# A change to a kernel

A Trainium2 kernel in Tile for eight cores. Each change is traced through the code before it is run; then its result is given, and at the end why.

## The inputs

From the reference program:

~~~python
kernel_name = 'mk_decoder_postln_d1_seqx_r8_79df36'
~~~

The reference program's inputs, by name, type and shape, before any split over the cores:

~~~text
x: bfloat16 [1, 1024, 128]
ctx_1024: bfloat16 [1, 6404, 128]
L0_attn_Wu: bfloat16 [128, 128]
L0_attn_bu: bfloat16 [128]
L0_attn_Wv: bfloat16 [128, 128]
L0_attn_bv: bfloat16 [128]
L0_attn_W1: bfloat16 [64, 64]
L0_attn_b1: bfloat16 [64]
L0_attn_W2: bfloat16 [64, 64]
L0_attn_b2: bfloat16 [64]
L0_attn_W3: bfloat16 [64, 128]
L0_attn_b3: bfloat16 [128]
L0_attn_Wo: bfloat16 [128, 128]
L0_attn_bo: bfloat16 [128]
L0_xattn_ln_l_w: bfloat16 [128]
L0_xattn_ln_l_b: bfloat16 [128]
L0_xattn_ln_c_w: bfloat16 [128]
L0_xattn_ln_c_b: bfloat16 [128]
L0_xattn_Wq: bfloat16 [128, 1024]
L0_xattn_Wkv: bfloat16 [128, 2048]
L0_xattn_Wo: bfloat16 [1024, 128]
L0_xattn_bo: bfloat16 [128]
L0_ffn_Wr: bfloat16 [8, 128]
L0_ffn_We: bfloat16 [8, 128, 128]
~~~

## The kernel

This version passes the check below. Parts that the changes do not touch are left out, as marked.

~~~python
import math
import ml_dtypes
import numpy as np
import concourse.bass as bass
import concourse.tile as tile
from concourse import mybir
from concourse.kernels.custom_comms.mesh import tile_mesh_einops_device
BF = mybir.dt.bfloat16
F32 = mybir.dt.float32
ACT = mybir.ActivationFunctionType
ALU = mybir.AluOpType
AX = mybir.AxisListType
ENG = mybir.EngineType
C8 = ("core_a", "core_b", "hbm")
GROUPS = [list(range(8))]
EPS = 1e-5
CAP = 385
E11 = float(np.exp(11.0))
EM11 = float(np.exp(-11.0))
# ... lines 20 to 30 left out
def _tables():
    bf = ml_dtypes.bfloat16
    L, E = 1024, 64
    pos = np.arange(L, dtype=np.float64)[:, None]
    div = np.exp(np.arange(0, E, 2, dtype=np.float64) * -(math.log(10000.0) / E))
    pe = np.zeros((L, E))
    pe[:, 0::2] = np.sin(pos * div)
    pe[:, 1::2] = np.cos(pos * div)
    peT = pe.T.astype(np.float32)
    hi = peT.astype(bf)
    lo = (peT - hi.astype(np.float32)).astype(bf)
    pe_hl = np.concatenate([hi, lo], 0)
    th = np.pi * (2 * np.arange(128) + 1) / 256.0
    r = np.arange(128)
    t = np.arange(256)
    fwd = np.concatenate([np.cos(np.outer(r, th)), -np.sin(np.outer(r, th))], 1)
    inv = np.concatenate([np.cos(np.outer(th, t)), -np.sin(np.outer(th, t))], 1) / 128.0
    eye = np.eye(128)
    cen = eye - 1.0 / 128
    up = np.triu(np.ones((128, 128)), 1)
    sel = np.tile(np.eye(16), (8, 1))
    sel2 = np.zeros((128, 12))
    sel2[:8, 0:4] = np.tile(np.eye(4), (2, 1))
    sel2[:16, 4:12] = np.tile(np.eye(8), (2, 1))
    dec = np.exp(-0.01 * (np.arange(8)[None, :] * 128 + np.arange(128)[:, None])).astype(np.float32)
# ... lines 56 to 70 stand in the diff
        tc.sbuf_pool(name="work", bufs=1) as wp,
        tc.sbuf_pool(name="ptile", bufs=7) as pp,
        tc.sbuf_pool(name="ep", bufs=2) as ep,
        tc.psum_pool(name="psS", bufs=2) as psS,
# ... lines 75 to 77 left out
    ):
        turn = [0, False]
        def bank(dt=F32, n=512):
            turn[0] ^= 1
            t = "m" if turn[1] or turn[0] else "z"
            return psM.tile([128, n], dt, name=t, tag=t)
        def bankb():
            return bank(BF, 1024)
        def zbank():
            return psM.tile([128, 512], F32, name="z", tag="z")
        def obank():
            return psO.tile([128, 512], F32, name="oda"), psO.tile([128, 512], F32, name="odb")
        def sbank():
            return psS.tile([128, 2, 512], F32, name="S", tag="S")
        mm = nc.tensor.matmul
# ... lines 93 to 99 stand in the diff
        cxt = cp.tile([4, 128], BF, name="cxt")
        w1 = cp.tile([128, 64], BF, name="w1")
        w2 = cp.tile([128, 64], BF, name="w2")
# ... lines 103 to 112 left out
        wo2 = cp.tile([128, 128], BF, name="wo2")
        wr_n = cp.tile([8, 128], BF, name="wr_n")
        we = cp.tile([128, 8, 128], BF, name="we")
        ctx = ins["ctx_1024"][0]
        def rowload(eng, a, n, name):
            eng.dma_start(row[0:1, a : a + n], ins[name][:].unsqueeze(0))
        def colload(eng, dst, name):
            eng.dma_start(dst, ins[name][:].unsqueeze(1))
        def dup(eng, dst, name, n):
            src = ins[name][:, :] if n > 1 else ins[name][:].unsqueeze(1)
            eng.dma_start(dst, src.unsqueeze(0).to_broadcast([2, 64, n]))
# ... lines 124 to 127 left out
        nc.sync.dma_start(ca[:], ca_d[:, :])
# ... lines 129 to 134 left out
        nc.sync.dma_start(cx[:], ctx[bass.ds(pid * 768, 768), :].rearrange("(p j) d -> p j d", j=6))
        nc.sync.dma_start(wuv[:, 0:16], ins["L0_attn_Wu"][:, :])
        nc.sync.dma_start(wuv[:, 16:32], ins["L0_attn_Wv"][:, :])
        wkv_v = ins["L0_xattn_Wkv"][:, :].rearrange("d (g n) -> d g n", g=2)
# ... lines 139 to 145 stand in the diff
        colload(nc.sync, colsb[:, 1:2], "L0_xattn_ln_l_w")
        colload(nc.sync, colsb[:, 2:3], "L0_xattn_ln_l_b")
        colload(nc.sync, colsb[:, 5:6], "L0_xattn_bo")
        nc.sync.dma_start(cxe[:], ctx[6144:6400, :].rearrange("(p j) d -> p j d", j=2))
        nc.sync.dma_start(cxt[:], ctx[6400:6404, :])
# ... lines 151 to 156 stand in the diff
        cen = cb[:, 512:640]
        upm = cb[:, 640:768]
        sel = cb[:, 768:784]
        sel2 = [cb[0:8, 784:788], cb[0:16, 788:796]]
        A.preload_act_table_set("gelu_apprx_tanh_and_others")
        ones = cp.tile([128, 128], BF, name="ones")
        V.memset(ones[:], 1.0)
        w3z = cp.tile([128, 2, 16], BF, name="w3z")
        V.memset(w3z[:], 0.0)
        avg = cp.tile([128, 128], BF, name="avg")
        V.memset(avg[:], 1.0 / 128)
        epsb = cp.tile([128, 2], F32, name="epsb")
        V.memset(epsb[:, 0:1], EPS)
        V.memset(epsb[:, 1:2], EPS * EPS)
        mhalf = cp.tile([128, 16], F32, name="mhalf")
        V.memset(mhalf[:], -0.5)
        kTz = cp.tile([128, 4, 2, 128], BF, name="kTz")
        V.memset(kTz[:], 0.0)
        mone = cp.tile([128, 2], F32, name="mone")
        V.memset(mone[:], -1.0)
        econ = cp.tile([128, 2], F32, name="econ")
        V.memset(econ[:], float(np.e))
        warm = bank()
        for _ in range(6):
            mm(warm[:].rearrange("p (a b) -> p a b", a=4), ones[:], ones[:].unsqueeze(1).to_broadcast([128, 4, 128]), start=True, stop=True, skip_group_check=True)
        def prsqrt(o, i, R, n):
            nc.gpsimd.tensor_scalar(o, i, EPS, None, op0=ALU.add)
            nc.gpsimd.tensor_tensor(o, o, mhalf[0:R, 0:n], op=ALU.pow)
        def stats(srcs, mv_):
            R = mv_.shape[0]
            sts = [ep.tile([128, 6], F32, name=f"bst{j}") for j in range(len(srcs))]
            for st, src in zip(sts, srcs):
                V.bn_stats(st[0:R, :], src)
            for j, st in enumerate(sts):
                V.bn_aggr(mv_[:, j, :], st[0:R, :])
        mvs = [wp.tile([128, 2, 2], F32, name=f"mv{h}") for h in range(3)]
        crs = [wp.tile([128, 2], F32, name=f"crs{h}") for h in range(3)]
        cns = [wp.tile([128, 2, 128], BF, name=f"cn{h}") for h in range(3)]
        cTs = [cp.tile([128, 256], BF, name=f"cT{h}") for h in range(3)]
        def cstat(h):
            stats([cx[:, 2 * h + j, :] for j in range(2)], mvs[h])
            prsqrt(crs[h][:], mvs[h][:, :, 1], 128, 2)
        def cnorm(h, eng):
            for j in range(2):
                eng.tensor_scalar(cns[h][:, j, :], cx[:, 2 * h + j, :], mvs[h][:, j, 0:1], crs[h][:, j : j + 1], op0=ALU.subtract, op1=ALU.mult)
        def ctransp(h, eng=None):
            ps = bankb()
            for j in range(2):
                nc.tensor.transpose(ps[:, j * 128 : j * 128 + 128], cns[h][:, j, :], ident)
            if eng is None:
                A.activation(cTs[h][:], ps[:, 0:256], ACT.Identity, bias=cols[:, 4:5], scale=cols[:, 3:4])
# ... lines 208 to 211 left out
        def kv_unit(h, u, bk, eng, first=True):
            if u < 4:
# ... lines 214 to 217 left out
                src = bk.rearrange("p (s c) -> p s c", s=2)
            else:
# ... lines 220 to 223 left out
                src = bk.rearrange("p (s c) -> p s c", s=4)
# ... lines 225 to 290 left out
        py = bank()
# ... lines 292 to 295 left out
        for k in range(8):
            for w, src in ((0, vri), (1, vsw)):
# ... lines 298 to 301 left out
                mm(pyv[:, :, k:8, :], ident, t[:, :, 0:n, :], start=(k == 0 and w == 0), stop=(k == 7 and w == 1), skip_group_check=True)
# ... lines 303 to 307 left out
        ys = wp.tile([128, 2, 8, 16], BF, name="ys")
# ... lines 309 to 311 left out
        ps = bank()
        pc = ps[:, 0:128].rearrange("p (a c) -> p a c", a=8)
        for ri in range(2):
            mm(pc, inv[:, ri * 256 : ri * 256 + 128], ys[:, ri], start=(ri == 0), stop=False, skip_group_check=True)
        for ri in range(2):
            mm(pc[:, 1:8, :], inv[:, ri * 256 + 128 : ri * 256 + 256], ys[:, ri, 0:7, :], start=False, stop=(ri == 1), skip_group_check=True)
        yb = wp.tile([128, 8, 16], BF, name="yb")
        V.tensor_tensor(yb[:], pc, ub[:], op=ALU.mult)
        kv_unit(0, 3, kbs[3], AC)
        cstat(2)
        ysend = wp.tile([16, 1024], BF, name="ysend")
        pt = bankb()
        for tb in range(8):
            nc.tensor.transpose(pt[0:16, tb * 128 : tb * 128 + 128], yb[:, tb, :], ident)
# ... lines 326 to 329 left out
        tile_mesh_einops_device(tc, yT[:], ysend[:], repeat="R c n -> S (R c) n", replica_groups=GROUPS, stream="y")
# ... lines 331 to 336 left out
        wm = wp.tile([128, 1], F32, name="wm")
        V.tensor_reduce(wm[:], wo1[:], axis=AX.X, op=ALU.add)
        wqf = cp.tile([128, 128], BF, name="wqf")
        V.tensor_scalar(wqf[:], wq[:], cols[:, 1:2], 0.125, op0=ALU.mult, op1=ALU.mult)
        wmn = wp.tile([128, 128], BF, name="wmn")
        V.tensor_scalar(wmn[:], avg[:], wm[:], -1.0, op0=ALU.mult, op1=ALU.mult)
        ps = bank()
        mm(ps[:, 0:1], wq[:], colsb[:, 2:3], start=True, stop=True, skip_group_check=True)
        mm(ps[:, 1:2], cen, colsb[:, 0:1], start=True, stop=True, skip_group_check=True)
        mm(ps[:, 2:3], cen, colsb[:, 5:6], start=True, stop=True, skip_group_check=True)
        bcol = cp.tile([128, 3], F32, name="bcol")
        V.tensor_copy(bcol[:], ps[:, 0:3])
        V.tensor_scalar(bcol[:, 0:1], bcol[:, 0:1], 0.125, None, op0=ALU.mult)
        b_q, b_o1, b_o2 = [bcol[:, i : i + 1] for i in range(3)]
        kv_unit(1, 0, kbs[0], AC)
        kv_unit(1, 1, kbs[1], VC)
# ... lines 353 to 359 stand in the diff
            mm(dst, wo1[:], yT[:, sl], start=False, stop=False)
            mm(dst, wmn[:], yT[:, sl], start=False, stop=True)
        s0 = slice(0, 256)
        pzb, pvb = bank(), bank()
        pz, pvar = pzb[:, 0:256], pvb[:, 0:256]
        zmm(pz, s0)
        sq = ep.tile([128, 256], BF, name="sq1")
        A.activation(sq[:], pz, ACT.Square, bias=b_o1)
        zsb = ep.tile([128, 256], BF, name="zsb")
        V.tensor_scalar(zsb[:], pz, b_o1, None, op0=ALU.add)
        mm(pvar, avg[:], sq[:], start=True, stop=True)
        zt = sbank()
# ... lines 372 to 374 left out
        l2 = ep.tile([128, 256], F32, name="l2")
        A.activation(l2[:], pvar, ACT.Ln, bias=epsb[:, 1:2], scale=1.0 + EPS)
        A.activation(l2[:], l2[:], ACT.Exp, scale=-0.5)
# ... lines 378 to 386 stand in the diff
        wrT = cp.tile([128, 8], BF, name="wrT")
        vT = cp.tile([128, 128], BF, name="vT")
# ... lines 389 to 401 stand in the diff
            ctransp(2, V)
            yield 1, 350
            for u in range(8):
                kv_unit(2, u, bank()[:], VC)
                yield 1, 600
            kv_send(2)
        def rbc(ps, c, w):
            k = 0 if c == 0 else 1
            nb = 2 if c == 0 else 4
            for b in range(2):
                j = nb * w + (0 if c == 0 else 2 * (c - 1)) + b
                mm(ps[:, b * 128 : b * 128 + 128], sel2[k][:, j : j + 1].to_broadcast([8 * (k + 1), 128]), rTs[k][:], start=True, stop=True, skip_group_check=True)
        def norm1(k, chunks):
# ... lines 415 to 425 stand in the diff
                mm(ps[:, b : b + 1], sqr[:, 128 * b : 128 * b + 128], avg[:, 0:1], start=True, stop=True, skip_group_check=True)
            rr = wp.tile([128, 8], F32, name="rr")
            V.tensor_scalar(rr[:, 0:nb], ps[:, 0:nb], 1.0 + EPS, EPS * EPS, op0=ALU.mult, op1=ALU.add)
            V.tensor_scalar(rr[:, nb : 2 * nb], ps[:, 0:nb], EPS, None, op0=ALU.add)
            nc.gpsimd.tensor_tensor(rr[:, 0 : 2 * nb], rr[:, 0 : 2 * nb], mhalf[:, 0 : 2 * nb], op=ALU.pow)
            yield 3, 150
            rhl = wp.tile([128, 16], BF, name="rhl")
            V.tensor_copy(rhl[:, 0 : 2 * nb], rr[:, 0 : 2 * nb])
            V.tensor_tensor(rhl[:, 2 * nb : 4 * nb], rr[:, 0 : 2 * nb], rhl[:, 0 : 2 * nb], op=ALU.subtract)
            yield 1, 200
            ps = bankb()
            nc.tensor.transpose(ps[0 : 4 * nb, 0:128], rhl[:, 0 : 4 * nb], ident)
            V.tensor_copy(rTs[k][:], ps[0 : 4 * nb, 0:128])
            yield 1, 130
        def latq(c):
# ... lines 441 to 447 stand in the diff
            V.tensor_scalar(qT[:, 256 + 256 * c : 512 + 256 * c], ps[:, 0:256], b_q, None, op0=ALU.add)
            yield 1, 400
        def tails(k):
            ps = bank()
            pst = ps[:].rearrange("k (h q) -> k h q", h=2)
            for h in range(2):
                for p in (2 * k, 2 * k + 1):
                    mm(pst[:, h, :], kTz[:, p, h, :], qT[:, 256 * p : 256 * p + 256], start=(p == 2 * k), stop=(p == 2 * k + 1), skip_group_check=True)
            yield 1, 0
            A.activation(Pts[k][:], pst, ACT.Exp)
            V.tensor_scalar(Pts[k][:], Pts[k][:], E11, EM11, op0=ALU.min, op1=ALU.max)
            yield 1, 200
        def bg_first():
            mve = wp.tile([128, 2, 2], F32, name="mve")
            mvt = wp.tile([4, 1, 2], F32, name="mvt")
            stats([cxe[:, j, :] for j in range(2)], mve)
            stats([cxt[:]], mvt)
            rse = wp.tile([128, 2], F32, name="rse")
            prsqrt(rse[:], mve[:, :, 1], 128, 2)
            rst = wp.tile([4, 1], F32, name="rst")
            prsqrt(rst[:], mvt[:, :, 1], 4, 1)
            V.memset(we[:, 0, 0:2], 0.0)
            nc.sync.dma_start(we[:], ins["L0_ffn_We"][:, :, :].rearrange("e d f -> d e f"))
            yield 1, 850
            yield from norm1(0, [0])
            cne = wp.tile([128, 2, 128], BF, name="cne")
            for j in range(2):
                V.tensor_scalar(cne[:, j, :], cxe[:, j, :], mve[:, j, 0:1], rse[:, j : j + 1], op0=ALU.subtract, op1=ALU.mult)
            cnt = wp.tile([4, 128], BF, name="cnt")
            V.tensor_scalar(cnt[:], cxt[:], mvt[:, 0, 0:1], rst[:], op0=ALU.subtract, op1=ALU.mult)
            yield 1, 450
            psb = bankb()
            for j in range(2):
                nc.tensor.transpose(psb[:, 128 * j : 128 * j + 128], cne[:, j, :], ident)
            nc.tensor.transpose(psb[:, 256:260], cnt[:], ca[0:4, 0:4])
            nc.tensor.transpose(psb[:, 264:272], wr_n[:], ca[0:8, 0:8])
            cTe = wp.tile([128, 260], BF, name="cTe")
            V.tensor_scalar(cTe[:], psb[:, 0:260], cols[:, 3:4], cols[:, 4:5], op0=ALU.mult, op1=ALU.add)
            V.tensor_copy(wrT[:], psb[:, 264:272])
            yield 1, 450
            ps = bank()
            mm(ps[:, 0:260], wkvo[:, 0, :], cTe[:], start=True, stop=True, skip_group_check=True)
            V.tensor_copy(kE[:], ps[:, 0:256])
            for p in range(4):
                for h in range(2):
                    hs = slice(64 * h, 64 * h + 64)
                    V.tensor_copy(kTz[hs, p, h, 32 * p : 32 * p + 4], ps[hs, 256:260])
            yield 1, 850
            ps = bank()
            for j in range(2):
                mm(ps[:, 128 * j : 128 * j + 128], cTe[:, 128 * j : 128 * j + 128], wkvo[:, 1, :], start=True, stop=True, skip_group_check=True)
            for p in range(4):
                mm(ps[32 * p : 32 * p + 4, 256:384], cTe[:, 256:260], wkvo[:, 1, :], start=True, stop=True, skip_group_check=True)
# ... lines 501 to 506 left out
            ps = bank()
            mm(ps[:, 0:8], cen, wrT[:], start=True, stop=True)
            V.tensor_copy(rhsX[:, 0:128], ident)
            V.tensor_copy(rhsX[:, 128:136], wrT[:])
            V.tensor_copy(rhsA[:, 0:128], cen)
            V.tensor_copy(rhsA[:, 128:136], ps[:, 0:8])
            V.tensor_tensor(wrl[:], ps[:, 0:8], rhsA[:, 128:136], op=ALU.subtract)
            yield 1, 450
            yield from norm1(1, [1, 2])
# ... lines 516 to 700 stand in the diff
            h, t = divmod(s, 16)
            r, j = divmod(t, 2)
            return kvR[h][:, r, 128 * j : 128 * j + 128], kvR[h][:, r, 256 + 128 * j : 384 + 128 * j]
        def qk(i):
            p, b = divmod(i, 25)
            S = psS.tile([128, 2, 2, NQ], F32, name="S", tag="S")
            for j in range(2):
                kt = ktile(b * 2 + j)[0]
                for c in range(2):
                    for h in range(2):
                        hs = slice(64 * h, 64 * h + 64)
                        mm(S[64 * c : 64 * c + 64, h, j, :], kt[hs, 64 * c : 64 * c + 64], qT[hs, p * NQ : p * NQ + NQ], start=True, stop=True, skip_group_check=True)
            return S
        ods = {0: None}
        def av(i):
            p, b = divmod(i, 25)
# ... lines 717 to 719 left out
            for j in range(2):
                s = b * 2 + j
                vt = ktile(s)[1]
                for oi in range(2):
                    for rh in range(2):
                        rs_ = slice(64 * rh, 64 * rh + 64)
                        for h in range(2):
                            w = vt[rs_, 64 * h : 64 * h + 64] if oi == 0 else ones[rs_, 0:64]
                            mm(od[rh][64 * h : 64 * h + 64, oi, :], w, P[rs_, h, j, :], start=(s == 0 and oi == 0), stop=(s == 49 and rh == 1), skip_group_check=True)
            if b == 24:
                ts = slice(32 * p, 32 * p + 4)
                for oi in range(2):
                    for h in range(2):
                        w = vT[ts, 64 * h : 64 * h + 64] if oi == 0 else ones[ts, 0:64]
                        mm(od[0][64 * h : 64 * h + 64, oi, :], w, Pts[p // 2][ts, h, :], start=False, stop=True, skip_group_check=True)
        def evac(p):
            od = ods[p]
            o1 = ep.tile([128, 2, NQ], F32, name="o1")
            os = ep.tile([128, 2, NQ], F32, name="os")
            if p < 3:
                V.tensor_copy(o1[:], od[1])
                V.tensor_tensor(os[:], od[0], o1[:], op=ALU.add)
                return os
            ld = ep.tile([128, NQ], F32, name="ld")
            A.copy(o1[:, 1], od[1][:, 1])
            V.tensor_copy(o1[:, 0], od[1][:, 0])
            V.tensor_tensor(os[:, 1], od[0][:, 1], o1[:, 1], op=ALU.add)
            V.tensor_tensor(os[:, 0], od[0][:, 0], o1[:, 0], op=ALU.add)
            A.activation(ld[:], os[:, 1, :], ACT.Ln)
            A.activation(ld[:], ld[:], ACT.Exp, scale=-1.0)
            return os[:, 0, :], ld
# ... lines 751 to 757 stand in the diff
        def av_next():
            k = pending.pop(0)
            av(k)
            if k % 25 == 24:
                p = k // 25
                return p, evac(p)
            return None
        def work(i):
            credit[0] = min(credit[0] + 620, 900)
            for b in list(bgs):
                while credit[0] > 0 and b[1] <= i:
                    try:
                        w, c = next(b[0])
                        b[1] = i + w
# ... lines 772 to 777 stand in the diff
            A.activation(P[:], Ss.pop(i)[:], ACT.Exp)
            V.tensor_scalar(P[:], P[:], E11, EM11, op0=ALU.min, op1=ALU.max)
            Ps[i] = P
# ... lines 781 to 783 left out
            if i >= LAG:
                pending.append(i - LAG)
            if hold:
                hold = False
            else:
                for _ in range(2):
# ... lines 790 to 805 stand in the diff
~~~

## The check

Each version is built for the chip and then run in the instruction-level simulator with its race detector on. The run must end, and the outputs must be finite and agree with the reference within bounds. A version can fail by a data race, a semaphore race, a deadlock, NaN or inf, wrong values, a read of memory that it has not written, or a refusal by the build. The simulator fills memory that was never written with NaN and refuses most reads of bytes that still belong to an earlier tile. Tile gives a tile its slot at its first write; tiles of one tag take their slots in the order in which the code first writes them, while other ready work may be reordered; a deadlock over slots is found when the kernel is built.

## Change 1, to the kernel above

~~~diff
--- before.py
+++ after.py
@@ -56,15 +56,20 @@
     dhi = dec.astype(bf)
     dlo = (dec - dhi.astype(np.float32)).astype(bf)
     ca = np.concatenate([eye, fwd, dhi, dlo], 1).astype(np.float32).astype(bf)
-    cb = np.concatenate([inv, cen, up, sel, sel2], 1).astype(np.float32).astype(bf)
-    return pe_hl, ca, cb
+    tp, tt = np.divmod(np.arange(128), 32)
+    lowp = (tp[:, None] < tp[None, :]) * 1.0
+    same = (tp[:, None] == tp[None, :]) * 1.0
+    lowt = same * (tt[:, None] < tt[None, :])
+    cb = np.concatenate([inv, cen, up, sel, sel2, lowp, same, lowt], 1).astype(np.float32).astype(bf)
+    return pe_hl, ca, cb, np.tril(np.ones((8, 8)), -1).astype(np.float32).astype(bf)
 def kernel(tc, ins, outs):
     nc = tc.nc
     out = outs[0]
-    pe_np, ca_np, cb_np = _tables()
+    pe_np, ca_np, cb_np, lt_np = _tables()
     pe_d = nc.inline_tensor(pe_np, name="tab_pe")
     ca_d = nc.inline_tensor(ca_np, name="tab_ca")
     cb_d = nc.inline_tensor(cb_np, name="tab_cb")
+    lt_d = nc.inline_tensor(lt_np, name="tab_lt")
     pid = nc.partition_id()
     with (
         tc.sbuf_pool(name="const", bufs=1) as cp,
@@ -93,7 +98,8 @@
         V, A = nc.vector, nc.scalar
         pe = cp.tile([128, 1024], BF, name="pe")
         ca = cp.tile([128, 400], BF, name="ca")
-        cb = cp.tile([128, 796], BF, name="cb")
+        cb = cp.tile([128, 1180], BF, name="cb")
+        lt = cp.tile([128, 8], BF, name="lt")
         x_nat = cp.tile([128, 8, 128], BF, name="x_nat")
         cx = cp.tile([128, 6, 128], BF, name="cx")
         cxe = cp.tile([128, 2, 128], BF, name="cxe")
@@ -139,7 +145,7 @@
         colload(nc.sync, colsb[:, 3:4], "L0_xattn_ln_c_w")
         colload(nc.sync, colsb[:, 4:5], "L0_xattn_ln_c_b")
         nc.sync.dma_start(wkv[:], wkv_v)
-        nc.sync.dma_start(cb[:], cb_d[:, :])
+        nc.sync.dma_start(cb[:, 0:796], cb_d[:, 0:796])
         nc.sync.dma_start(wo1[:], ins["L0_attn_Wo"][:, :])
         nc.sync.dma_start(wq[:], ins["L0_xattn_Wq"][:, :])
         colload(nc.sync, colsb[:, 0:1], "L0_attn_bo")
@@ -151,6 +157,8 @@
         nc.sync.dma_start(wkvo[:], wkv_v[:, :, bass.ds(pid * 128, 128)])
         nc.sync.dma_start(wo2[:], ins["L0_xattn_Wo"][:, :])
         nc.sync.dma_start(wr_n[:], ins["L0_ffn_Wr"][:, :])
+        nc.sync.dma_start(cb[:, 796:1180], cb_d[:, 796:1180])
+        nc.sync.dma_start(lt[:], lt_d[bass.ds(pid, 1), :].to_broadcast([128, 8]))
         ident = ca[:, 0:128]
         fwd = ca[:, 128:384]
         inv = cb[:, 0:512]
@@ -353,7 +361,7 @@
         kv_unit(1, 2, kbs[2], AC)
         kv_unit(1, 3, kbs[3], VC)
         cnorm(2, V)
-        x1 = cp.tile([128, 1024], F32, name="x1")
+        zs = cp.tile([128, 1024], F32, name="zs")
         qT = cp.tile([128, 1024], BF, name="qT")
         def zmm(dst, sl):
             mm(dst, cen, xT[:, sl], start=True, stop=False)
@@ -378,9 +386,6 @@
         qf = ep.tile([128, 256], F32, name="qf")
         V.tensor_tensor(qf[:], zt[:, 0, 0:256], l2[:], op=ALU.mult)
         V.tensor_scalar(qT[:, s0], qf[:], b_q, None, op0=ALU.add)
-        l1 = ep.tile([128, 256], F32, name="l1")
-        A.activation(l1[:], pvar, ACT.Ln, bias=epsb[:, 0:1])
-        A.activation(l1[:], l1[:], ACT.Exp, scale=-0.5)
         for u, bk, eng in ((4, oda[:], AC), (5, odb[:], VC), (6, kvb_[:, 0, :], AC)):
             kv_unit(1, u, bk, eng, False)
         turn[1] = True
@@ -389,13 +394,19 @@
         Pts = [cp.tile([128, 2, 256], BF, name=f"Pt{k}") for k in range(2)]
         kE = cp.tile([128, 256], BF, name="kE")
         vE = cp.tile([128, 2, 128], BF, name="vE")
-        zs = cp.tile([128, 768], F32, name="zs")
         rTs = [cp.tile([8 * (k + 1), 128], BF, name=f"rT{k}") for k in range(2)]
         rhsX = cp.tile([128, 136], BF, name="rhsX")
         rhsA = cp.tile([128, 136], BF, name="rhsA")
         wrl = cp.tile([128, 8], BF, name="wrl")
+        zown = cp.tile([128, 3, 32], F32, name="zown")
+        xho = cp.tile([128, 96], BF, name="xho")
+        xlo = cp.tile([128, 96], BF, name="xlo")
+        xh3 = cp.tile([128, 256], BF, name="xh3")
+        xl3 = cp.tile([128, 256], BF, name="xl3")
+        RS = cp.tile([128, 8, 3, 32], BF, name="RS")
+        Mall = cp.tile([96, 8, 8], BF, name="Mall")
         def bg_kv():
-            V.scalar_tensor_tensor(x1[:, s0], pz, b_o1, l1[:], op0=ALU.add, op1=ALU.mult)
+            V.tensor_scalar(zs[:, s0], pz, b_o1, None, op0=ALU.add)
             kv_unit(1, 7, bank()[:], VC)
             kv_send(1)
             yield 1, 900
@@ -415,11 +426,11 @@
             nb = 2 * len(chunks)
             sqr = wp.tile([128, 512], BF, name="sqr")
             for n, c in enumerate(chunks):
-                cs = slice(256 * c, 256 * c + 256)
                 ps = bank()
                 zmm(ps[:, 0:256], slice(256 + 256 * c, 512 + 256 * c))
-                V.tensor_scalar(zs[:, cs], ps[:, 0:256], b_o1, None, op0=ALU.add)
-                V.tensor_tensor(sqr[:, 256 * n : 256 * n + 256], zs[:, cs], zs[:, cs], op=ALU.mult)
+                zc_ = zs[:, 256 + 256 * c : 512 + 256 * c]
+                V.tensor_scalar(zc_, ps[:, 0:256], b_o1, None, op0=ALU.add)
+                V.tensor_tensor(sqr[:, 256 * n : 256 * n + 256], zc_, zc_, op=ALU.mult)
                 yield 1, 730
             ps = bank()
             for b in range(nb):
@@ -441,7 +452,7 @@
             ps = bank()
             rbc(ps, c, 0)
             latr = wp.tile([128, 256], BF, name="latr")
-            V.tensor_tensor(latr[:], zs[:, 256 * c : 256 * c + 256], ps[:, 0:256], op=ALU.mult)
+            V.tensor_tensor(latr[:], zs[:, 256 + 256 * c : 512 + 256 * c], ps[:, 0:256], op=ALU.mult)
             yield 1, 340
             ps = bank()
             mm(ps[:, 0:256], wqf[:], latr[:], start=True, stop=True)
@@ -516,185 +527,234 @@
             yield from latq(1)
             yield from latq(2)
             yield from tails(1)
-        masks = cp.tile([128, 8, 8], BF, name="masks")
+            nc.sync.dma_start(zown[:], zs[:].rearrange("c (p s t) -> c p s t", p=4, s=8)[:, 0:3, bass.ds(pid, 1), :].rearrange("c p s t -> c p (s t)"))
+            yield 4, 0
+            zo = zown[:].rearrange("c p t -> c (p t)")
+            sqo = wp.tile([128, 96], BF, name="sqo")
+            V.tensor_tensor(sqo[:], zo, zo, op=ALU.mult)
+            yield 1, 170
+            ps = bank()
+            mm(ps[:, 0:96], avg[:], sqo[:], start=True, stop=True)
+            lo = wp.tile([128, 96], F32, name="lo")
+            yield 1, 0
+            A.activation(lo[:], ps[:, 0:96], ACT.Ln, bias=epsb[:, 0:1])
+            yield 1, 0
+            A.activation(lo[:], lo[:], ACT.Exp, scale=-0.5)
+            yield 1, 0
+            V.tensor_tensor(lo[:], lo[:], zo, op=ALU.mult)
+            V.tensor_scalar(xho[:], lo[:], b_o2, None, op0=ALU.add)
+            V.scalar_tensor_tensor(xlo[:], lo[:], b_o2, xho[:], op0=ALU.add, op1=ALU.subtract)
+            yield 1, 600
+            ps = bank()
+            rbc(ps, 2, 1)
+            x1 = wp.tile([128, 256], F32, name="x1")
+            V.tensor_tensor(x1[:], zs[:, 768:1024], ps[:, 0:256], op=ALU.mult)
+            yield 1, 340
+            V.tensor_scalar(xh3[:], x1[:], b_o2, None, op0=ALU.add)
+            yield 1, 250
+            V.scalar_tensor_tensor(xl3[:], x1[:], b_o2, xh3[:], op0=ALU.add, op1=ALU.subtract)
+            yield 1, 400
+        mask3 = cp.tile([128, 2, 8], BF, name="mask3")
         NQ = 256
-        zbusy = [False]
-        def epilogue(p, os, last):
-            G = V if last else nc.gpsimd
-            qs = slice(p * NQ, p * NQ + NQ)
+        def einops(o, i, **kw):
+            tile_mesh_einops_device(tc, o, i, replica_groups=GROUPS, stream="e", **kw)
+        def proj(p, os):
             on = ep.tile([128, NQ], BF, name="on")
-            if not last:
-                ld = ep.tile([128, NQ], F32, name="ld")
-                yield 1, 0
-                A.activation(ld[:], os[:, 1, :], ACT.Ln)
-                yield 1, 0
-                A.activation(ld[:], ld[:], ACT.Exp, scale=-1.0)
-                yield 1, 0
-                V.tensor_tensor(on[:], os[:, 0, :], ld[:], op=ALU.mult)
-            else:
-                V.tensor_tensor(on[:], os[0][:], os[1][:], op=ALU.mult)
+            ld = ep.tile([128, NQ], F32, name="ld")
+            yield 1, 0
+            A.activation(ld[:], os[:, 1, :], ACT.Ln)
+            yield 1, 0
+            A.activation(ld[:], ld[:], ACT.Exp, scale=-1.0)
+            yield 1, 0
+            V.tensor_tensor(on[:], os[:, 0, :], ld[:], op=ALU.mult)
             yield 1, 340
             ps = bank()
             mm(ps[:, 0:NQ], wo2[:], on[:], start=True, stop=True)
             pout = ep.tile([128, NQ], BF, name="pout")
-            if last:
-                A.copy(pout[:, 0:128], ps[:, 0:128])
-                V.tensor_copy(pout[:, 128:256], ps[:, 128:256])
-            else:
-                V.tensor_copy(pout[:], ps[:, 0:NQ])
+            V.tensor_copy(pout[:], ps[:, 0:NQ])
+            einops(RS[:, :, p, :], pout[:], rearrange="R c (S n) -> S c R n")
+            yield 1, 340
+        def route(E, T, n, lg, mk, mk1, dm, rsd, eb):
+            m8 = ep.tile([T, n, 8], F32, name=f"m8{n}")
+            lgv = lg[:, :, 0:8]
+            E.tensor_scalar(eb, lg[:, :, 8], EPS, EPS * EPS, op0=ALU.mult, op1=ALU.add)
+            for i in range(n):
+                V.max(m8[:, i, :], lgv[:, i, :])
+            V.tensor_tensor(mk, lgv, m8[:, :, 1:2].to_broadcast([T, n, 8]), op=ALU.is_ge)
+            E.tensor_tensor(dm, m8[:, :, 1], m8[:, :, 0], op=ALU.subtract)
+            V.tensor_tensor(mk1, lgv, m8[:, :, 0:1].to_broadcast([T, n, 8]), op=ALU.is_ge)
+            E.tensor_tensor(dm, dm, rsd, op=ALU.mult)
+        def weights(E, T, n, wt, kp, mk1, dm, t1, u1):
+            E.tensor_tensor(wt, mk1, u1.unsqueeze(2).to_broadcast([T, n, 8]), op=ALU.mult)
+            E.tensor_tensor(kp, kp, t1.unsqueeze(2).to_broadcast([T, n, 8]), op=ALU.mult)
+            E.tensor_tensor(wt, wt, dm.unsqueeze(2).to_broadcast([T, n, 8]), op=ALU.add)
+            E.tensor_tensor(wt, wt, kp, op=ALU.mult)
+        def ffn_own():
+            G, T = nc.gpsimd, 96
+            ps = bank()
+            mm(ps[:, 0:T], ident, xho[:], start=True, stop=False)
+            mm(ps[:, 0:T], ident, xlo[:], start=False, stop=False)
+            for r in range(8):
+                mm(ps[:, 0:T], cen, RS[:, r, :, :].rearrange("c p t -> c (p t)"), start=False, stop=(r == 7))
+            zh = wp.tile([128, T], BF, name="zho")
+            zl = wp.tile([128, T], BF, name="zlo")
+            sq = wp.tile([128, T], BF, name="sqo2")
+            V.tensor_copy(zh[:], ps[:, 0:T])
+            V.tensor_tensor(zl[:], ps[:, 0:T], zh[:], op=ALU.subtract)
+            V.tensor_tensor(sq[:], zh[:], zh[:], op=ALU.mult)
+            yield 1, 450
+            zb = zbank()
+            zv = zb[0:T, 0:137].rearrange("p (a f) -> p a f", a=1)
+            mm(zb[0:T, 0:136], zh[:], rhsX[:], start=True, stop=False, skip_group_check=True)
+            mm(zb[0:T, 0:136], zl[:], rhsX[:], start=False, stop=False, skip_group_check=True)
+            mm(zb[0:T, 136:137], sq[:], avg[:, 0:1], start=False, stop=True, skip_group_check=True)
+            lg = wp.tile([T, 1, 9], F32, name="lgo")
+            V.tensor_copy(lg[:], zv[:, :, 128:137])
+            rsd = wp.tile([T, 1], F32, name="rsdo")
+            eb = wp.tile([T, 1], F32, name="ebo")
+            dm = wp.tile([T, 1], F32, name="dmo")
+            mk = wp.tile([T, 1, 8], BF, name="mko")
+            mk1 = wp.tile([T, 1, 8], F32, name="mk1o")
+            prsqrt(rsd[:], lg[:, :, 8], T, 1)
+            route(G, T, 1, lg, mk[:], mk1[:], dm[:], rsd[:], eb[:])
+            einops(Mall[:].rearrange("p s e -> p (s e)"), mk[:, 0, :], repeat="R p e -> S p (R e)")
+            yield 2, 400
+            t1 = wp.tile([T, 1], F32, name="t1o")
+            u1 = wp.tile([T, 1], F32, name="u1o")
+            G.tensor_tensor(dm[:], econ[0:T, 0:1], dm[:], op=ALU.pow)
+            G.tensor_scalar(t1[:], dm[:], 1.0, None, op0=ALU.add)
+            G.tensor_scalar(u1[:], dm[:], -1.0, 1.0, op0=ALU.mult, op1=ALU.add)
+            G.tensor_tensor(t1[:], t1[:], mone[0:T, 0:1], op=ALU.pow)
+            yield 2, 0
+            ma = wp.tile([T, 2, 8], BF, name="ma")
+            ml = wp.tile([T, 8, 8], BF, name="ml")
+            V.tensor_tensor(ml[:], Mall[:], lt[0:T, :].unsqueeze(2).to_broadcast([T, 8, 8]), op=ALU.mult)
+            for k, src in ((0, Mall), (1, ml)):
+                V.tensor_reduce(ma[:, k, :], src[:].rearrange("p s e -> p e s"), axis=AX.X, op=ALU.add)
+            yield 1, 350
+            pp_ = zb[0:T, 288:296]
+            mm(pp_, cb[0:T, 796 : 796 + T], ma[:, 0, :], start=False, stop=False, skip_group_check=True)
+            mm(pp_, cb[0:T, 924 : 924 + T], ma[:, 1, :], start=False, stop=False, skip_group_check=True)
+            mm(pp_, cb[0:T, 1052 : 1052 + T], mk[:, 0, :], start=False, stop=True, skip_group_check=True)
+            kp = wp.tile([T, 1, 8], F32, name="kpo")
+            V.scalar_tensor_tensor(kp[:, 0, :], pp_, float(CAP) - 0.5, mk[:, 0, :], op0=ALU.is_lt, op1=ALU.mult)
+            wt = wp.tile([T, 1, 8], F32, name="wto")
+            weights(G, T, 1, wt[:], kp[:], mk1[:], dm[:], t1[:], u1[:])
+            yield 2, 100
+            prs = []
+            for g in range(2):
+                pr = wp.tile([T, 4, 128], BF, name=f"pro{g}")
+                ps = bank()
+                mm(ps[0:T, :], zh[:], we[:, g * 4 : g * 4 + 4, :].rearrange("d e f -> d (e f)"), start=True, stop=True)
+                V.tensor_tensor(pr[:], ps[0:T, :].rearrange("p (e f) -> p e f", e=4), wt[:, 0, 4 * g : 4 * g + 4].unsqueeze(2).to_broadcast([T, 4, 128]), op=ALU.mult)
+                prs.append(pr)
+                yield 1, 620
+            for g in range(2):
+                for e in range(4):
+                    mm(zb[0:T, 0:128], ca[0:T, 0:T], prs[g][:, e, :], start=False, stop=(g == 1 and e == 3), skip_group_check=True)
+            yield 1, 0
+            mv2 = wp.tile([T, 1, 2], F32, name="mv2o")
+            rs3 = wp.tile([T, 1], F32, name="rs3o")
+            stats([zb[0:T, 0:128]], mv2)
+            G.tensor_tensor(rs3[:], mv2[:, :, 1], eb[:], op=ALU.add)
+            G.tensor_tensor(rs3[:], rs3[:], mhalf[0:T, 0:1], op=ALU.pow)
+            yield 2, 300
+            ob = wp.tile([T, 128], BF, name="obo")
+            oall = wp.tile([T, 8, 128], BF, name="oall")
+            V.tensor_scalar(ob[:], zb[0:T, 0:128], mv2[:, 0, 0:1], rs3[:], op0=ALU.subtract, op1=ALU.mult)
+            einops(oall[:].rearrange("p s f -> p (s f)"), ob[:], repeat="R p f -> S p (R f)")
+            ov = out[0, 0:768, :].rearrange("(p s t) f -> p t s f", p=3, s=8)
+            for p in range(3):
+                nc.sync.dma_start(ov[p], oall[32 * p : 32 * p + 32, :, :])
+            yield 1, 260
+        def last_pass(os):
+            p, G = 3, V
+            qs = slice(768, 1024)
+            on = ep.tile([128, NQ], BF, name="on")
+            V.tensor_tensor(on[:], os[0][:], os[1][:], op=ALU.mult)
+            ps = bank()
+            mm(ps[:, 0:NQ], wo2[:], on[:], start=True, stop=True)
+            pout = ep.tile([128, NQ], BF, name="pout")
+            A.copy(pout[:, 0:128], ps[:, 0:128])
+            V.tensor_copy(pout[:, 128:256], ps[:, 128:256])
             rs = ep.tile([128, NQ], BF, name="rs")
-            tile_mesh_einops_device(tc, rs[:], pout[:], rearrange="R (S a) n -> S (R a) n", replica_groups=GROUPS, stream="e")
-            yield 1, 340
-            if p > 0:
-                ps = bank()
-                rbc(ps, p - 1, 1)
-                V.tensor_tensor(x1[:, qs], zs[:, qs.start - 256 : qs.stop - 256], ps[:, 0:256], op=ALU.mult)
-                yield 1, 340
-            xh = ep.tile([128, NQ], BF, name="xh")
-            xl = ep.tile([128, NQ], BF, name="xl")
-            V.tensor_scalar(xh[:], x1[:, qs], b_o2, None, op0=ALU.add)
-            yield 1, 250
-            V.scalar_tensor_tensor(xl[:], x1[:, qs], b_o2, xh[:], op0=ALU.add, op1=ALU.subtract)
-            yield 2, 400
-            ps = bank()
-            mm(ps[0:16, 0:NQ], sel, rs[:], start=True, stop=True)
-            a16 = ep.tile([16, NQ], BF, name="a16")
-            if last:
-                A.copy(a16[:, 0:128], ps[0:16, 0:128])
-                V.tensor_copy(a16[:, 128:256], ps[0:16, 128:256])
-            else:
-                V.tensor_copy(a16[:], ps[0:16, 0:NQ])
-            at = ep.tile([128, NQ], BF, name="at")
-            tile_mesh_einops_device(tc, at[:], a16[:], repeat="R c n -> S (R c) n", replica_groups=GROUPS, stream="e")
-            yield 1, 340
-            while zbusy[0]:
-                yield 1, 0
-            zbusy[0] = True
+            einops(rs[:], pout[:], rearrange="R (S a) n -> S (R a) n")
             zb = zbank()
             zv = zb[:, 0:274].rearrange("p (a f) -> p a f", a=2)
             tss = [slice(i * 128, i * 128 + 128) for i in range(2)]
             for i, ts in enumerate(tss):
-                mm(zv[:, i, 0:136], xh[:, ts], rhsX[:], start=(i == 0), stop=False, skip_group_check=True)
-                mm(zv[:, i, 0:136], xl[:, ts], rhsX[:], start=False, stop=False, skip_group_check=True)
+                mm(zv[:, i, 0:136], xh3[:, ts], rhsX[:], start=(i == 0), stop=False, skip_group_check=True)
+                mm(zv[:, i, 0:136], xl3[:, ts], rhsX[:], start=False, stop=False, skip_group_check=True)
             pp_ = zb[:, 288:304].rearrange("p (a e) -> p a e", a=2)
-            for j in range(2 * p):
-                mm(pp_, ones[:], masks[:, j : j + 1, :].to_broadcast([128, 2, 8]), start=False, stop=False, skip_group_check=True)
-            if last:
-                pzt = bank()
-                mm(pzt[:, 0:NQ], ident, xh[:], start=True, stop=False)
-                mm(pzt[:, 0:NQ], ident, xl[:], start=False, stop=False)
-            yield 3, 0
-            if not last:
-                pzt = bank()
-                mm(pzt[:, 0:NQ], ident, xh[:], start=True, stop=False)
-                mm(pzt[:, 0:NQ], ident, xl[:], start=False, stop=False)
-            mm(pzt[:, 0:NQ], cen, at[:], start=False, stop=True)
+            for r in range(8):
+                mm(pp_, ones[0:96, :], Mall[:, r : r + 1, :].to_broadcast([96, 2, 8]), start=False, stop=False, skip_group_check=True)
+            pzs = sbank()
+            pzt = pzs[:, 0, 0:NQ]
+            mm(pzt, ident, xh3[:], start=True, stop=False)
+            mm(pzt, ident, xl3[:], start=False, stop=False)
+            ps = bank()
+            mm(ps[0:16, 0:NQ], sel, rs[:], start=True, stop=True)
+            a16 = ep.tile([16, NQ], BF, name="a16")
+            A.copy(a16[:, 0:128], ps[0:16, 0:128])
+            V.tensor_copy(a16[:, 128:256], ps[0:16, 128:256])
+            at = ep.tile([128, NQ], BF, name="at")
+            einops(at[:], a16[:], repeat="R c n -> S (R c) n")
+            mm(pzt, cen, at[:], start=False, stop=True)
             for i, ts in enumerate(tss):
                 mm(zv[:, i, 0:136], at[:, ts], rhsA[:], start=False, stop=False, skip_group_check=True)
                 mm(zv[:, i, 128:136], at[:, ts], wrl[:], start=False, stop=True, skip_group_check=True)
             zh = ep.tile([128, NQ], BF, name="zh")
             sq = ep.tile([128, NQ], BF, name="sq2")
-            if last:
-                A.activation(sq[:], pzt[:, 0:NQ], ACT.Square)
-                V.tensor_copy(zh[:], pzt[:, 0:NQ])
-            else:
-                V.tensor_copy(zh[:], pzt[:, 0:NQ])
-                yield 0, 540
-                V.tensor_tensor(sq[:], zh[:], zh[:], op=ALU.mult)
-            yield 1, 200
+            A.activation(sq[:], pzt, ACT.Square)
+            V.tensor_copy(zh[:], pzt)
             for i, ts in enumerate(tss):
                 mm(zv[:, i, 136:137], sq[:, ts], avg[:, 0:1], start=False, stop=True, skip_group_check=True)
             pxs = []
-            if last:
-                for i, ts in enumerate(tss):
-                    px_ = sbank()
-                    for g in range(2):
-                        mm(px_[:, g, :], zh[:, ts], we[:, g * 4 : g * 4 + 4, :].rearrange("d e f -> d (e f)"), start=True, stop=True)
-                    pxs.append(px_[:].rearrange("p g (e f) -> p (g e) f", e=4))
+            for i, ts in enumerate(tss):
+                px_ = sbank()
+                for g in range(2):
+                    mm(px_[:, g, :], zh[:, ts], we[:, g * 4 : g * 4 + 4, :].rearrange("d e f -> d (e f)"), start=True, stop=True)
+                pxs.append(px_[:].rearrange("p g (e f) -> p (g e) f", e=4))
             lg = ep.tile([128, 2, 9], F32, name="lg")
             V.tensor_copy(lg[:], zv[:, :, 128:137])
             rsd = ep.tile([128, 2], F32, name="rsd")
             eb = ep.tile([128, 2], F32, name="eb")
-            if last:
-                A.activation(rsd[:], lg[:, :, 8], ACT.Ln, bias=epsb[:, 0:1])
-                A.activation(rsd[:], rsd[:], ACT.Exp, scale=-0.5)
-            else:
-                prsqrt(rsd[:], lg[:, :, 8], 128, 2)
-            G.tensor_scalar(eb[:], lg[:, :, 8], EPS, EPS * EPS, op0=ALU.mult, op1=ALU.add)
-            lgv = lg[:, :, 0:8]
-            m8 = ep.tile([128, 2, 8], F32, name="m8")
-            for i in range(2):
-                V.max(m8[:, i, :], lgv[:, i, :])
+            A.activation(rsd[:], lg[:, :, 8], ACT.Ln, bias=epsb[:, 0:1])
+            A.activation(rsd[:], rsd[:], ACT.Exp, scale=-0.5)
             dm = ep.tile([128, 2], F32, name="dm")
-            G.tensor_tensor(dm[:], m8[:, :, 1], m8[:, :, 0], op=ALU.subtract)
-            mk = masks[:, 2 * p : 2 * p + 2, :]
-            V.tensor_tensor(mk, lgv, m8[:, :, 1:2].to_broadcast([128, 2, 8]), op=ALU.is_ge)
-            G.tensor_tensor(dm[:], dm[:], rsd[:], op=ALU.mult)
+            mk = mask3[:]
             mk1 = ep.tile([128, 2, 8], F32, name="mk1")
-            V.tensor_tensor(mk1[:], lgv, m8[:, :, 0:1].to_broadcast([128, 2, 8]), op=ALU.is_ge)
-            if last:
-                A.activation(dm[:], dm[:], ACT.Exp)
-            else:
-                G.tensor_tensor(dm[:], econ[:], dm[:], op=ALU.pow)
-            yield 1, 400
+            route(G, 128, 2, lg, mk, mk1[:], dm[:], rsd[:], eb[:])
+            A.activation(dm[:], dm[:], ACT.Exp)
             mm(pp_, upm, mk, start=False, stop=False, skip_group_check=True)
-            mm(pp_[:, 1, :], ones[:], masks[:, 2 * p, :], start=False, stop=True, skip_group_check=True)
+            mm(pp_[:, 1, :], ones[:], mask3[:, 0, :], start=False, stop=True, skip_group_check=True)
             kp = ep.tile([128, 2, 8], F32, name="kp")
             V.scalar_tensor_tensor(kp[:], pp_, float(CAP) - 0.5, mk, op0=ALU.is_lt, op1=ALU.mult)
             t1 = ep.tile([128, 2], F32, name="t1")
             u1 = ep.tile([128, 2], F32, name="u1")
             wt = ep.tile([128, 2, 8], F32, name="wt")
-            G.tensor_scalar(t1[:], dm[:], 1.0, None, op0=ALU.add)
-            G.tensor_scalar(u1[:], dm[:], -1.0, 1.0, op0=ALU.mult, op1=ALU.add)
-            if last:
-                V.reciprocal(t1[:], t1[:])
-            else:
-                G.tensor_tensor(t1[:], t1[:], mone[:], op=ALU.pow)
-            G.tensor_tensor(wt[:], mk1[:], u1[:].unsqueeze(2).to_broadcast([128, 2, 8]), op=ALU.mult)
-            G.tensor_tensor(kp[:], kp[:], t1[:].unsqueeze(2).to_broadcast([128, 2, 8]), op=ALU.mult)
-            G.tensor_tensor(wt[:], wt[:], dm[:].unsqueeze(2).to_broadcast([128, 2, 8]), op=ALU.add)
-            G.tensor_tensor(wt[:], wt[:], kp[:], op=ALU.mult)
-            if last:
-                ne = 5
-                for i in range(2):
-                    pr = ep.tile([128, 8, 128], BF, name=f"pr{i}")
-                    V.tensor_tensor(pr[:, 0:ne, :], pxs[i][:, 0:ne, :], wt[:, i, 0:ne].unsqueeze(2).to_broadcast([128, ne, 128]), op=ALU.mult)
-                    for e in range(ne, 8):
-                        A.activation(pr[:, e, :], pxs[i][:, e, :], ACT.Copy, scale=wt[:, i, e : e + 1])
-                    for e in range(8):
-                        mm(zv[:, i, 0:128], ident, pr[:, e, :], start=False, stop=(e == 7), skip_group_check=True)
-            else:
-                yield 5, 100
-                for i, ts in enumerate(tss):
-                    for g in range(2):
-                        pr = ep.tile([128, 4, 128], BF, name=f"pr{g}")
-                        ps = bank()
-                        mm(ps[:], zh[:, ts], we[:, g * 4 : g * 4 + 4, :].rearrange("d e f -> d (e f)"), start=True, stop=True)
-                        V.tensor_tensor(pr[:], ps[:].rearrange("p (e f) -> p e f", e=4), wt[:, i, 4 * g : 4 * g + 4].unsqueeze(2).to_broadcast([128, 4, 128]), op=ALU.mult)
-                        yield 1, 620
-                        for e in range(4):
-                            mm(zv[:, i, 0:128], ident, pr[:, e, :], start=False, stop=(g == 1 and e == 3), skip_group_check=True)
-                yield 1, 0
+            V.tensor_scalar(t1[:], dm[:], 1.0, None, op0=ALU.add)
+            V.tensor_scalar(u1[:], dm[:], -1.0, 1.0, op0=ALU.mult, op1=ALU.add)
+            V.reciprocal(t1[:], t1[:])
+            weights(V, 128, 2, wt[:], kp[:], mk1[:], dm[:], t1[:], u1[:])
+            ne = 5
             mv2 = ep.tile([128, 2, 2], F32, name="mv2")
             rs3 = ep.tile([128, 2], F32, name="rs3")
+            prs = [ep.tile([128, 8, 128], BF, name=f"pr{i}") for i in range(2)]
+            for i in range(2):
+                V.tensor_tensor(prs[i][:, 0:ne, :], pxs[i][:, 0:ne, :], wt[:, i, 0:ne].unsqueeze(2).to_broadcast([128, ne, 128]), op=ALU.mult)
+                for e in range(ne, 8):
+                    A.activation(prs[i][:, e, :], pxs[i][:, e, :], ACT.Copy, scale=wt[:, i, e : e + 1])
+                for e in range(8):
+                    mm(zv[:, i, 0:128], ident, prs[i][:, e, :], start=False, stop=(e == 7), skip_group_check=True)
             stats([zv[:, i, 0:128] for i in range(2)], mv2)
-            if last:
-                for i in range(2):
-                    A.activation(rs3[:, i : i + 1], mv2[:, i, 1:2], ACT.Ln, bias=eb[:, i : i + 1])
-                    A.activation(rs3[:, i : i + 1], rs3[:, i : i + 1], ACT.Exp, scale=-0.5)
-            else:
-                G.tensor_tensor(rs3[:], mv2[:, :, 1], eb[:], op=ALU.add)
-                G.tensor_tensor(rs3[:], rs3[:], mhalf[:, 0:2], op=ALU.pow)
-            yield 3, 600
             ob = ep.tile([128, 2, 128], BF, name="ob")
             for i in range(2):
+                A.activation(rs3[:, i : i + 1], mv2[:, i, 1:2], ACT.Ln, bias=eb[:, i : i + 1])
+                A.activation(rs3[:, i : i + 1], rs3[:, i : i + 1], ACT.Exp, scale=-0.5)
+            for i in range(2):
                 V.tensor_scalar(ob[:, i, :], zv[:, i, 0:128], mv2[:, i, 0:1], rs3[:, i : i + 1], op0=ALU.subtract, op1=ALU.mult)
-                if last:
-                    nc.sync.dma_start(out[0, qs.start + 128 * i : qs.start + 128 * i + 128, :], ob[:, i, :])
-            if not last:
-                nc.sync.dma_start(out[0, qs, :].rearrange("(a p) f -> p a f", p=128), ob[:])
-            zbusy[0] = False
-            yield 1, 520
+                nc.sync.dma_start(out[0, qs.start + 128 * i : qs.start + 128 * i + 128, :], ob[:, i, :])
         def ktile(s):
             if s >= 48:
                 return kE[:, 128 * (s - 48) : 128 * (s - 48) + 128], vE[:, s - 48, :]
@@ -751,7 +811,7 @@
         N, LAG = 100, 3
         Ss = {0: qk(0), 1: qk(1)}
         Ps = {}
-        bgs = [[bg_kv(), 0], [bg_first(), 1]]
+        bgs = [[bg_kv(), 0, None], [bg_first(), 1, None]]
         pending = []
         hold = False
         credit = [0]
@@ -772,6 +832,8 @@
                         credit[0] -= c
                     except StopIteration:
                         bgs.remove(b)
+                        if b[2]:
+                            bgs.append([b[2](), i + 6, None])
                         break
         for i in range(N):
             P = pp.tile([128, 2, 2, NQ], BF, name="P")
@@ -790,16 +852,15 @@
                     if pending:
                         done = av_next()
                         if done:
-                            bgs.append([epilogue(*done, False), i + 2])
+                            bgs.append([proj(*done), i + 2, ffn_own if done[0] == 2 else None])
                             credit[0] -= 1200
                             hold = True
                             break
         pending += range(N - LAG, N)
         print("left", [(b[1]) for b in bgs])
-        while pending:
-            done = av_next()
         while bgs:
             for _ in bgs.pop(0)[0]:
                 pass
-        for _ in epilogue(*done, True):
-            pass
+        while pending:
+            done = av_next()
+        last_pass(done[1])
~~~

### Trace

1. The hunks in order.
   - Tables: `cb` gains `lowp`, `same`, `lowt` (128 columns each); a new 8x8 `lt` holds strictly lower ones.
   - Tiles: `cb` goes to [128, 1180], `lt` is [128, 8].
   - DMAs: `cb` is loaded in 0:796 and 796:1180; `lt` is row `pid` broadcast.
   - `x1` [128,1024] F32 in `cp` becomes `zs`; `l1` and its two activations go.
   - New `cp` tiles: `zown`, `xho`, `xlo`, `xh3`, `xl3`, `RS`, `Mall`. `bg_kv` now writes `zs[:, s0]`.
   - `norm1` and `latq` index `zs` at 256+256c.
   - `bg_first` gets a tail making `xho/xlo` and `xh3/xl3`; `epilogue` is split into `proj`, `ffn_own`, `last_pass`.
   - Scheduler: `bgs` entries get a third field; the background work is drained before the last `av` calls.

2. Column offsets of `cb`: 512 + 128 + 128 + 16 + 12 = 796, then 924, 1052, 1180. The slices `cb[0:T, 796 : 796 + T]`, `924`, `1052` therefore hit `lowp`, `same` and `lowt`. Both DMAs write disjoint columns and together all 1180.

3. Who writes `zs[:, 0:256]` before `zown` reads it? `V.tensor_scalar(zs[:, s0], pz, b_o1, ...)` is the first statement of `bg_kv`, the first entry of `bgs`; `bg_first` is entered later. Chunks 0, 1, 2 write 256:512, 512:768, 768:1024 in `norm1(0,[0])` and `norm1(1,[1,2])`, both before the DMA in the generator. The source view has p=4, s=8, t=32, which is 1024; slicing p 0:3 and one s gives [128,3,32], the shape of `zown`. Tile orders the DMA after those writes.

4. Does removing `l1` lose the first norm of the slice `s0`, columns 0:256? Its tokens are now normalised in the own-token block: `avg` times `sqo`, Ln with `epsb[:, 0:1]`, Exp at -0.5, times `zo`. That is the old formula on 96 columns. For chunk 2, `rbc(ps, 2, 1)` gives k=1, nb=4, j = 4+2+b = 6, 7, within the 8 columns of `sel2[1]`; `rr[:, nb:2*nb]` holds the matching factor. Values agree.

5. `RS`: `"R c (S n) -> S c R n"` sends columns 32S..32S+31 of each core's `pout` to core S. With p = 0, 1, 2 the three calls fill all of [128,8,3,32]. `ffn_own` is appended only after the p=2 `proj` has ended, so every slice has its write traced earlier. `RS[:, r]` flattened is p*32+t, the order of `xho`. Centring each partial with `cen` and summing eight is the old gathered sum.

6. Is the capacity position right? Token p*256 + s*32 + t on core s sits at partition 32p+t. Tokens before it are all s of lower p (`lowp` with the sum over s), same p with lower s (`same` with the `lt`-masked sum), and same p and s with lower t (`lowt` with `mk`). For pid=0 the `lt` row is zero; for pid=7 seven ones. The counts in `ma` are at most 8, exact in bf16. For the last pass, eight matmuls of `ones[0:96, :]` with `Mall[:, r]` count all 768 earlier tokens, then `upm` and `mask3` add the local part.

7. PSUM bits in `ffn_own`: `mm(zb[0:T, 0:136], zh[:], rhsX[:], start=True ...)` writes partitions 0-95 and clears the bank's bits in three quadrants. The Trainium skill's PSUM page says a matmul without that flag overwrites where the bit is clear, so column 136 and columns 288:296 begin cleanly although `start=False`. Later the eight `pr` products add onto columns 0:128, which hold z from `rhsX`'s identity. In `last_pass` the first `zv` matmul clears all four quadrants before `pp_`.

8. Bank slots. Does `last_pass` block on tag S? It takes three S tiles over two double-bank slots: `pzs`, px0, px1. px1 needs `pzs` released; its readers `A.activation(sq[:], pzt, ...)` and `V.tensor_copy(zh[:], pzt)` stand before the px matmuls and depend on neither. `pzt` needs `at`, which comes through `a16` from tag m. No cycle.

9. Can an open `m` tile block across a yield? The new tail does `mm(ps[:, 0:96], avg[:], sqo[:])`, yields, then reads on ACT. If `proj` takes `bank()` in between, its matmul waits for that read. The read needs only the finished matmul, and the ACT work ahead of it is exponentials of scores; which `qk` call feeds each is in left-out lines, but scores are made two ahead at the start (`Ss = {0: qk(0), 1: qk(1)}`), so those matmuls would precede the waiting one. No cycle shows.

10. Could `ffn_own` never start? The callback fires only inside `work`, not in the drain. Item k=74 is pending at i=77; up to two `av` run per trip and holds cost one trip each, so `proj` starts near i=79. Costs are 0, 0, 0, 340, 340 with 620 credit a trip after the 1200 debit, giving an end near i=86 and a start of `ffn_own` near 92, before 100. Whatever remains is drained before `last_pass`, so `Mall` is written before its read.

11. Operands. GpSimd calls in `ffn_own` take only SBUF tiles (`lg`, `m8`, `kp`, `mv2`), in keeping with the Trainium skill's statement that GpSimd cannot reach PSUM. Each VectorE instruction has one PSUM tensor at most. `ca[0:T, 0:T]` is a 96x96 identity against `prs` [96,128]; shapes agree. `prs` are two tags of 2048 bytes each, as before.

12. One open operand: `V.tensor_reduce(ma[:, k, :], ..., op=ALU.add)` writes bf16, while the older `wm` reduction wrote F32. Is it refused as low-precision accumulation? Numerically it is exact; whether a permission is set stands in unprinted lines (75 to 77 are in the context list). The Trainium skill does not say. It stays a risk, not a finding.

13. Output and space: `oall[32p:32p+32]` is [t, s, f], written to `ov[p]` with the same order; rows 0-767 there and 768-1023 in `last_pass`. Space: `zs` replaces `x1` and the old `zs` (-3072 bytes), `l1`, `xh`, `xl` leave `ep` (-4096), against about 10 KiB of new tiles; growth is small and the total cannot be formed.

14. Weighing: no certain fault was reached. The riskiest new access is the read of `Mall` and `RS` filled by other cores, closed by `ffn_own` being chained behind the p=2 `proj` and by the drain ahead of `last_pass`. The remaining doubt is a build refusal over the bf16 reduction. The forecast is a pass.

Verdict before the run: it passes the check (chance of passing: 66 in 100).

### Result

The version was refused by the build.

~~~text
ValueError: Not accumulating in float32! This might be a precision bug. Fix or silence `with nc.allow_low_precision(reason=...):`
~~~

## Trying a fix

Step 12 raised this fault as a risk. "Not accumulating in float32!" fits `V.tensor_reduce(ma[:, k, :], ..., op=ALU.add)`, whose output `ma` is declared `BF`. The sum needs an F32 output, then a bf16 copy for the matmuls. The other printed add reduction, into `wm`, is F32 already.

~~~diff
--- before.py
+++ after.py
@@ -628,8 +628,10 @@
             yield 2, 0
             ma = wp.tile([T, 2, 8], BF, name="ma")
+            maf = wp.tile([T, 2, 8], F32, name="maf")
             ml = wp.tile([T, 8, 8], BF, name="ml")
             V.tensor_tensor(ml[:], Mall[:], lt[0:T, :].unsqueeze(2).to_broadcast([T, 8, 8]), op=ALU.mult)
             for k, src in ((0, Mall), (1, ml)):
-                V.tensor_reduce(ma[:, k, :], src[:].rearrange("p s e -> p e s"), axis=AX.X, op=ALU.add)
+                V.tensor_reduce(maf[:, k, :], src[:].rearrange("p s e -> p e s"), axis=AX.X, op=ALU.add)
+            V.tensor_copy(ma[:], maf[:])
             yield 1, 350
             pp_ = zb[0:T, 288:296]
~~~

Both reductions now write F32, and one copy after the loop fills all of `ma` in bf16. The counts are whole numbers of at most 8, so the copy is exact. The new tile costs 64 bytes per partition before padding. The larger risk is a second fault behind the refusal, since the rest of `ffn_own` and all of `last_pass` had not yet been built: slots, shapes or the gathers could still fail. A pass is more likely than not. Chance of passing: 73 in 100.

The patched version passed the check.

The run confirms the cause: with only the destination of the two reductions changed, the build goes through and the check passes. The patched version was not run on a chip. The patch cures the fault, since the sums are now written in float32 and narrowed by a separate copy that is exact for these counts. It gives up no part of the change; it adds one VectorE instruction and the small tile `maf`. No other printed add-reduction needs mending.

## Why change 1 failed

The rule comes from the build's message: an add-reduction is to accumulate into float32 unless it stands under `nc.allow_low_precision(reason=...)`, and without that the builder objects to the output's dtype whatever values the data hold. That the sums fit bf16 exactly is therefore no defence. Before the change the printed code had one add-reduction, into an F32 tile, so the check had nothing to refuse there.

On a chip. The build refuses this version, so no program exists and nothing reaches a chip.

The trace in hindsight. Step 12 reached the right line and the right question, then left it as "a risk, not a finding", because a permission might be in force from unprinted lines. The printed code showed none around the reduction, and the only add-reduction printed before the change wrote F32. Still, only the build's message, seen after the run, names low-precision accumulation as a ground for refusal; the section on the check speaks of "a refusal by the build" in general. Step 14 then forecast a pass although it named this doubt as the one remaining.

Step 11 gives `prs` as "two tags of 2048 bytes each, as before". That fits only `last_pass`; the `prs` of `ffn_own`, which the sentence before it discusses, are the new tags `pro0` and `pro1` in `wp`, [96, 4, 128] in bf16, 1024 bytes each. The slip has no part in the refusal.

Step 13 says the growth is small, and net of the tiles that go this is not contradicted. The listed new `cp` tiles are 384+192+192+512+512+1536+128 bytes, plus 768 for `cb` and 16 for `lt`, while `wp` gains more, among them `x1` at 1024 and `oall` at 2048; the patched version fits.

To carry over. When a change adds a `tensor_reduce` with `ALU.add`, check the destination's dtype first: a bf16 output with no visible `allow_low_precision` around it is to be forecast as a build refusal, even if the sums are exact.
